# A change to a kernel

A Trainium2 kernel in raw Bass. Each change is traced through the code before it is run; then its result is given, and at the end why.

## The inputs

From the reference program:

~~~python
kernel_name = 'mk_gnn_resnorm_d1_gnn_r8_82d4e1'
~~~

The reference program's inputs, by name, type and shape:

~~~text
x: float32 [12500, 128]
src: int32 [200000]
dst: int32 [200000]
edge_attr_42: float32 [200000, 42]
edge_weight: float32 [200000]
node_vec: float32 [12500]
L0_gnn_w_rel1: float32 [10, 128, 128]
L0_gnn_root1: float32 [128, 128]
L0_gnn_b1: float32 [128]
L0_gnn_w_rel2: float32 [10, 128, 128]
L0_gnn_root2: float32 [128, 128]
L0_gnn_b2: float32 [128]
~~~

## The kernel

This version passes the check below. Parts that the changes do not touch are left out, as marked.

~~~python
import concourse.bass as bass
from concourse import mybir
from contextlib import ExitStack
F32 = mybir.dt.float32
BF16 = mybir.dt.bfloat16
I32 = mybir.dt.int32
U32 = mybir.dt.uint32
ALU = mybir.AluOpType
ACT = mybir.ActivationFunctionType
AX = mybir.AxisListType
N = 12500
E = 200000
C = 128
R = 10
MSG = 42
TYPE0 = 16
P = 128
GT = 8
# ... lines 19 to 22 left out
W = 96
U = 4
# ... lines 25 to 45 left out
def general_path(nc, ctx, branch_sems, x, src, dst, edge_attr, w_rel1, root1, b1, w_rel2, root2, b2, out, table1, table2,
# ... lines 47 to 49 left out
    with mem:
        def sb(name, shape, dt=F32):
            return mem.enter_context(nc.sbuf_tensor("g_" + name, shape, dt))
# ... lines 53 to 107 left out
        S = room[:, 0:2 * GT * W].rearrange("p (q j w) -> p q j w", q=2, j=GT)
# ... lines 109 to 158 left out
        agg_ready = sem("agg_ready")
# ... lines 160 to 185 left out
        def load_attr(eng, i, last=False, done=None):
# ... lines 187 to 275 left out
        def general_sp(sp):
# ... lines 277 to 337 left out
            def fin_io(u, last, first):
                if not first:
# ... lines 340 to 363 left out
        def general_act(act):
            a_ = nc.scalar
            def take_xt(b, q, n, used):
                act.wait_ge(xt_ready, b + 1)
                if used is not None:
                    act.wait_ge(root_ready, used)
                a_.copy(h_s[:, q, 0:n], ps_xt[q][:, 0:n]).then_inc(xt_done, 1)
            def take_block(l, u, q, n, first=False):
                b = u * 2 + q
                bt = b + l * NBLOCK
                for k, (o, w) in enumerate(YCHUNK):
                    act.wait_ge(y_ready, bt * 3 + (k + 1))
                    if not first:
# ... lines 377 to 389 left out
            for q in range(2):
                take_block(0, 0, q, P, first=True)
# ... lines 392 to 407 left out
            def next_indices(l, i, s):
                act.wait_ge(agg_ready, i * U + (l * NGROUP + s + 1))
# ... lines 410 to 472 left out
        def general_pe(pe):
            t_ = nc.tensor
            def turn_x(w, r, n=P, first=False):
# ... lines 476 to 478 left out
                if not first:
# ... lines 480 to 494 left out
            turn_x(0, 0, first=True)
            turn_x(0, 1, first=True)
# ... lines 497 to 547 left out
            def aggregate(l, i, s):
# ... lines 549 to 551 left out
                for j in range(GT):
                    last = t_.matmul(sums, lhsT=rows[:, s, j, :], rhs=S[:, s % 2, j, :],
                                     start=(j == 0), stop=(j == GT - 1))
                last.then_inc(agg_ready, 1)
# ... lines 556 to 619 left out
        def general_dve(dve):
# ... lines 621 to 665 left out
            G_ = NGROUP
# ... lines 667 to 675 left out
            first = row_min[:, 0:G_].rearrange("a (i u) -> a i u", u=U)[:, :, 0]
            link(v_.tensor_tensor(row_tmp[:, LAG:TURNS], first[:, LAG:TURNS], turn_min[:, LAG:TURNS], ALU.is_ge))
# ... lines 678 to 691 left out
            def bc1(ap, n, w):
                return ap.rearrange("p (u w) -> p u w", u=1).to_broadcast([P, n, w])
            def make_hit(slot, g):
                return v_.tensor_tensor(hit[:, slot, :, :], bc1(iota_w[:, :], GT, W), bc(tiles(rel_t, g), GT, W),
                                        ALU.is_equal)
            def make_hit_typ(slot, g):
                return v_.tensor_tensor(hit_typ[:, slot, :, :], bc1(iota_r[:, :], GT, R), bc(tiles(typ_t, g), GT, R),
# ... lines 699 to 701 left out
            def make_types(turn, chain, before, used, again=False):
                cols = bass.ds(turn * (U * GT), U * GT)
                def step(n, ins):
                    ins.then_inc(chain, 1)
                    dve.wait_ge(chain, before + (n + 1))
# ... lines 707 to 709 left out
                dve.sem_inc(used, 1)
                step(2, v_.tensor_tensor(ahit[:, :, :], ahit[:, :, :], bc1(rev_r[:, :], U * GT, R), ALU.mult))
# ... lines 712 to 763 left out
            def make_S(i, s):
                return v_.tensor_tensor(S[:, s % 2, :, :], hit[:, s, :, :], bc(tiles(c_t, i * U + s), GT, W),
                                        ALU.mult)
            def add_sums(l, i, s):
                g = i * U + s
                base = dve.value_load(row_base[0:1, bass.ds(g, 1)], min_val=0, max_val=N - 1)
                dve.wait_ge(agg_ready, g + (l * NGROUP + 1))
# ... lines 771 to 776 left out
            with dve.Fori(0, TURNS) as i:
                for s in range(U):
# ... lines 779 to 789 left out
                    make_S(i, s).then_inc(S_ready, 1)
# ... lines 791 to 887 left out
            for start, end, behind in SPANS:
                with dve.Fori(start, end) as i:
                    for s in range(U):
# ... lines 891 to 893 left out
                        make_S(i, s).then_inc(S_ready, 1)
# ... lines 895 to 916 left out
TILES = -(-E // P)
LAPS = 14
HALVES = 2 * LAPS
OCTS = 7
HT = OCTS * GT
HQ = HT // 4
HN = 448
RN = 2 * HN
TPAD = HALVES * HT
QUADS = TPAD // 4
CHUNKS = -(-TILES // P)
FULLT = E // P
HALFT = E - FULLT * P
NATF = (CHUNKS - 1) * P
START = (0, 5, 12, 19)
WIDE = (13, 16, 18, 20)
WN = 20
TCOL = R * WN
QWIN = START[3] + WIDE[3]
USED = (R + 1) * QWIN
RING = RN + QWIN
HE = HT * P
NH = HN // 4
ENDN = N - (HALVES - 1) * HN
ENDE = E - (HALVES - 1) * HE
ENDP = ENDE // HT
ENDJ = ENDE - ENDP * HT
SHORT = TPAD - TILES
REALQ = -(-TILES // 4)
EARLY = 192
# ... lines 947 to 952 stand in the diff
assert 0 < ENDN <= HN and ENDN % 4 == 0 and TPAD >= TILES and SHORT < GT
PE_ = mybir.EngineType.PE
DVE_ = mybir.EngineType.DVE
IN_RANGE = "the flag that chooses this path is computed from the same rows and bounds them"
def gnn_kernel(nc, x, src, dst, edge_attr, w_rel1, root1, b1, w_rel2, root2, b2, out, table1, table2,
               type_row, row_scratch):
    ctx = ExitStack()
    with ctx:
        def sb(name, shape, dt=F32):
            return ctx.enter_context(nc.sbuf_tensor(name, shape, dt))
        def ps(name, shape=(P, 512)):
            return ctx.enter_context(nc.psum_tensor(name, list(shape), F32))
        def sem(name):
            return ctx.enter_context(nc.semaphore(name))
        consts_done = sem("consts_done")
        small_set = sem("small_set")
        pad_set = sem("pad_set")
        first_in = sem("first_in")
        src_in = sem("src_in")
        dst_in = sem("dst_in")
        next_in = sem("next_in")
        quads_in = sem("quads_in")
        nat_ready = sem("nat_ready")
# ... lines 976 to 988 left out
        rows_in = [sem(f"rows_in{k}") for k in range(OCTS)]
# ... lines 990 to 1002 left out
        S_ready = [sem(f"S_ready{o}") for o in range(OCTS)]
        agg_ready = [sem(f"agg_ready{o}") for o in range(OCTS)]
        added = [[sem(f"added{o}_{h}") for h in range(2)] for o in range(OCTS)]
# ... lines 1006 to 1035 left out
        z_mid = sem("z_mid")
        z_sq = sem("z_sq")
        z_var = sem("z_var")
        z_std = sem("z_std")
        z_rstd = sem("z_rstd")
        o_ready = sem("o_ready")
        NCONST = 9
        branch_sems = [attr_max, attr_used, attr_rev, typ_ready, typ_saved, typ_in, typ_turned, comb_ready, typ_taken,
                       comb_saved, comb_in, idx_a, idx_b, *S_ready, *agg_ready, *added[0], *added[1], *added[2],
                       *added[3], *added[4], *added[5], *added[6], fold_read, fold_done, cnt_ready, cnt_saved, cnt_in,
                       *bc_ready, *rc_step, *scaled, ring_zeroed, x_in_done, x_end_in, xt_turned, xt_ready, xt_in, root_done,
                       out_ready, outT_taken, back_turned, h_ready, hT_saved, rows_saved, z_ready, z_sum, z_mid, z_sq,
                       z_var, z_std, z_rstd, o_ready]
        general_pool, general_sp, general_act, general_pe, general_dve = general_path(
            nc, ctx, branch_sems, x, src, dst, edge_attr, w_rel1, root1, b1, w_rel2, root2, b2, out, table1, table2,
            type_row, row_scratch)
        ident = sb("ident", [P, P])
        iota_c = sb("iota_c", [P, TCOL + WN])
        rev_r = sb("rev_r", [P, R])
        p4 = sb("p4", [P, 32])
        base4 = sb("base4", [P, P])
        sel = sb("sel", [CROWS, R, P], BF16)
        zero_f = sb("zero_f", [P, 1])
# ... lines 1059 to 1068 stand in the diff
        base_s = sb("base_s", [P, CHUNKS])
        small = sb("small", [P, 2 * CHUNKS])
        place = sb("place", [P, 4])
        good_p = sb("good_p", [P, 4])
        sorted_p = sb("sorted_p", [P, 1])
        idx_0 = sb("idx_0", [P, GT], U32)
# ... lines 1075 to 1082 stand in the diff
        attr = sb("attr", [P, 2, HT, MSG])
        amax = sb("amax", [P, HT])
        ahit = sb("ahit", [P, HT, R])
        typ_p = sb("typ_p", [P, HT])
# ... lines 1087 to 1093 stand in the diff
        ring = sb("ring", [P, R + 1, RING])
# ... lines 1095 to 1101 stand in the diff
        x_end = sb("x_end", [LATE // 2, 2, C])
        xt_s = sb("xt_s", [P, HN])
        outT = sb("outT", [P, 4 * C])
        h_s = sb("h_s", [NH, 4, C])
        z_s = sb("z_s", [NH, 4, C])
        o_s = h_s
        stat = sb("stat", [NH, 4, 4])
        z_end = sb("z_end", [LATE // 2, 4, C])
        stat_end = sb("stat_end", [LATE // 2, 4, 4])
        spare = attr[:, 0, :, :].rearrange("p t m -> p (t m)")
        outT_end = spare[:, 0:ENDN]
        h_early = spare[0:EARLY // 2, 512:512 + 2 * C].rearrange("p (c d) -> p c d", c=2)
        sq_s = spare[0:NH, 768:768 + 4 * C].rearrange("p (c d) -> p c d", c=4)
        sq_end = spare[0:LATE // 2, 1280:1280 + 2 * C].rearrange("p (c d) -> p c d", c=2)
        rc_f = [z[0:R, :, :].rearrange("p c d -> p (c d)") for z in (z_s, z_end)]
        ps_agg = [ps(f"ps_agg{q}", (P, 2, 512)) for q in range(2)]
        ps_bc = ps("ps_bc", (P, 2, 512))
        ps_out = ps("ps_out")
        ps_iota = ps("ps_iota")
        tp_bank = [ps_agg[q // 2][:, q % 2, :] for q in range(4)]
        late_bc = [ps_bc[:, 0, :], ps_bc[:, 1, :], ps_agg[1][:, 1, :], ps_agg[0][:, 0, :], ps_agg[0][:, 1, :]]
        late_out, late_back = ps_agg[1][:, 0, :], ps_bc[:, 0, :]
        htab, h_ahead = table2[0:N, :], table1[0:N, :]
# ... lines 1125 to 1143 left out
        def is_(b, what):
            return isinstance(b, int) and b == what
        def bc(ap, n, w):
            return ap.rearrange("p (n u) -> p n u", u=1).to_broadcast([P, n, w])
        def bc1(ap, n, w):
            return ap.rearrange("p (u w) -> p u w", u=1).to_broadcast([P, n, w])
        def nodes_of(b):
            return ENDN if is_(b, HALVES - 1) else HN
# ... lines 1152 to 1158 left out
        def quads_of(b, o):
            return 1 if is_(b, HALVES - 1) and o == OCTS - 1 else 2
        assert REALQ == QUADS - 1
        blk = ctx.enter_context(nc.Block())
        @blk.gpsimd
        def _(pool):
# ... lines 1165 to 1178 left out
            for tile, step, count in ((half_row, HN, HALVES), (lap_row, RN, LAPS)):
                g_.iota(tile[:].rearrange("a (l q) -> a l q", l=count), pattern=[[step, count], [0, QUADS // count]],
# ... lines 1181 to 1189 left out
            for o in range(1, OCTS):
# ... lines 1191 to 1197 left out
            with pool.If(fast > 0):
                for l in range(2):
# ... lines 1200 to 1202 left out
                    for b, before, with_it, par, past in halves(pool, l):
                        if l == 0 and is_(b, 0):
                            continue
                        for o in range(OCTS):
                            if o in (0, 4):
                                pool.wait_ge(idx_b if o else idx_a, before)
                                if not isinstance(b, int):
                                    pool.sem_inc(held, 1)
                            if l and is_(b, 0) and o == AHEAD:
                                pool.wait_ge(rows_saved, 16 * PARTS)
                            pool.wait_ge(agg_ready[o], before)
                            if not isinstance(b, int):
                                pool.sem_inc(held, 1)
                            for j in range(GT - SHORT if is_(b, HALVES - 1) and o == OCTS - 1 else GT):
                                gather(l, o, j, idx_s[:, par, o * GT + j:o * GT + j + 1],
                                       h_ahead if is_(b, 0) and o < AHEAD else htab)
        @blk.sync
        def _(sp):
            def load_natural(ap, nat, done):
                tile = nat[:, :, :].bitcast(I32)
                sp.dma_start(tile[:, 0:CHUNKS - 1, 0:P], ap[0:NATF * P].rearrange("(k p c) -> p k c", p=P, c=P)
                             ).then_inc(done, 16)
                sp.dma_start(tile[0:FULLT - NATF, CHUNKS - 1, 0:P],
                             ap[NATF * P:FULLT * P].rearrange("(p c) -> p c", c=P)).then_inc(done, 16)
                sp.dma_start(tile[FULLT - NATF:FULLT - NATF + 1, CHUNKS - 1, 0:HALFT],
                             ap[FULLT * P:E].rearrange("(p c) -> p c", p=1)).then_inc(done, 16)
            def load_attr(b, par):
                if is_(b, HALVES - 1):
# ... lines 1231 to 1254 left out
            with sp.If(fast > 0):
# ... lines 1256 to 1288 left out
                for b, before, with_it, par, past in halves(sp, 0, singly=2):
                    last = is_(b, HALVES - 1)
                    if isinstance(b, int):
                        nth, times = with_it + 1, with_it * 16 + 16
                    else:
                        nth, times = sp.snap(with_it + 1), sp.snap(with_it * 16 + 16)
                    if not (isinstance(b, int) and b >= HALVES - 2):
                        sp.wait_ge(attr_used, with_it)
                        hold(b)
                        load_attr(b + 2, par)
                    if not last:
                        sp.wait_ge(typ_turned, with_it)
                        turn_typ(b + 1, nth, times)
                    if not is_(b, 0):
                        sp.wait_ge(xt_turned, before)
# ... lines 1304 to 1310 left out
                    if not is_(b, 0):
                        save_counts(b - 1, before)
                        save_part(b - 1, 0, HN, before, h_s)
# ... lines 1314 to 1327 left out
                for b, before, with_it, par, past in halves(sp, 1, singly=1):
                    n = nodes_of(b)
                    if not (isinstance(b, int) and b < 2):
                        save_out(b - 2, 0, HN, sp.snap(before - (HALVES + 1)) if not isinstance(b, int) else b - 1, o_s)
# ... lines 1332 to 1338 left out
                    if not is_(b, 0):
                        sp.wait_ge(z_ready, sp.snap(before - HALVES) if not isinstance(b, int) else b)
                        hold(b)
                    load_x(b, EARLY if is_(b, END) else HN)
# ... lines 1343 to 1348 left out
        def _(act):
# ... lines 1350 to 1353 left out
            act.dma_start(first_q[0:1, 0:REALQ - 1].bitcast(I32),
# ... lines 1355 to 1357 left out
            act.dma_start(first_q[0:1, REALQ - 1:REALQ].bitcast(I32), dst[e:e + 1].rearrange("(a b) -> a b", a=1)
                          ).then_inc(quads_in, 16)
            after = nat_d[:, :, P:P + 1].bitcast(I32)
            act.dma_start(after[:, 0:CHUNKS - 1, :],
# ... lines 1362 to 1364 left out
            act.dma_start(after[0:more, CHUNKS - 1, :],
                          dst[(NATF + 1) * P:FULLT * P].rearrange("(p c) -> p c", c=P)[:, 0:1],
                          allow_slow_non_contiguous=True).then_inc(next_in, 16)
            act.dma_start(after[more:more + 1, CHUNKS - 1, :], dst[FULLT * P:FULLT * P + 1].rearrange("(a b) -> a b", a=1)
# ... lines 1369 to 1381 left out
            with act.If(fast > 0):
# ... lines 1383 to 1392 left out
                def take_xt(b, before, with_it):
                    n = nodes_of(b)
                    act.wait_ge(xt_turned, with_it)
                    if not is_(b, 0):
                        act.wait_ge(root_done, before)
# ... lines 1398 to 1434 left out
                for l in range(2):
                    for b, before, with_it, par, past in halves(act, l):
                        last = is_(b, END)
# ... lines 1438 to 1442 left out
                        if not (l == 1 and last):
                            if not (l == 0 and is_(b, 0)):
                                act.wait_ge(agg_ready[6], before)
# ... lines 1446 to 1448 left out
                            if l == 1 or last:
                                act.wait_ge(S_ready[6], before)
# ... lines 1451 to 1456 left out
                        if l == 0 and not is_(b, 0):
                            take_xt(b - 1, prev, before)
                        if not (l == 1 and known and b >= HALVES - 2):
                            act.wait_ge(agg_ready[3], with_it)
# ... lines 1461 to 1463 left out
                        if not is_(b, 0):
                            if not last:
                                clear(1 - par, HN, past)
                            if l == 0:
                                saved = None if is_(b, 1) else (prev * 16 if known else act.snap(prev * 16))
                                take_out(l, b - 1, 0, HN, None if is_(b, 1) else prev, past, saved)
                                take_rows(b - 1, HN, past, saved, h_s)
                            else:
                                take_out(l, b - 1, 0, HN, prev, past, PARTS * 16 if is_(b, 1) else None)
                                made = b if known else act.snap(before - HALVES)
# ... lines 1474 to 1476 left out
                        if l == 0 and not last:
                            act.wait_ge(comb_ready, with_it + 1 if known else act.snap(with_it + 1))
# ... lines 1479 to 1501 left out
        def _(pe):
            t_ = nc.tensor
            pe.wait_ge(consts_done, NCONST)
            def turn(nat, n):
                for q, bank in enumerate(tp_bank):
                    if n:
                        pe.wait_ge(turn_taken, q + 1)
                    for c in range(min(4, CHUNKS - 4 * q)):
# ... lines 1510 to 1514 left out
            t_.matmul(ps_out[:, 0:CHUNKS], lhsT=base4[:, :], rhs=nat_d[:, :, 0], start=True, stop=True
                      ).then_inc(base_turned, 1)
            pe.wait_ge(nat_ready, 3)
            turn(nat_r, 1)
            pe.wait_ge(nat_ready, 4)
            t_.transpose(ps_bc[0:1, 0, 0:P], sorted_p[:, 0:1], ident[:, :]).then_inc(row_turned, 1)
            pe.wait_ge(flags_done, 1)
            fast = pe.value_load(flag_i[0:1, 0:1], min_val=0, max_val=1)
            with pe.If(fast < 1):
                pe.wait_ge(clean, 1)
                general_pe(pe)
            with pe.If(fast > 0):
                def hold(b):
                    if not isinstance(b, int):
                        pe.sem_inc(held, 1)
                def turn_types(made, times, b=0):
                    pe.wait_ge(typ_in, times)
                    if made is not None:
                        pe.wait_ge(scaled[4], made)
                    hold(b)
                    t_.transpose(ps_bc[:, 0, 0:HT], typ_n[:, :], ident[0:HT, 0:HT]).then_inc(typ_turned, 1)
                def aggregate(l, b, par, o, h):
                    bank = ps_agg[(par + o) % 2][:, h, :]
                    used = (R + 1 - l) * QWIN
                    t_.matmul(bank[:, 0:used], lhsT=zero_b[:, 0:P], rhs=zero_b[:, 0:used], start=True, stop=False)
                    sums = bank[:, 0:R * QWIN].rearrange("p (r n) -> p r n", n=QWIN)
                    for j in range(4):
# ... lines 1542 to 1548 stand in the diff
                            ins = t_.matmul(bank[:, R * QWIN + lo:R * QWIN + lo + w],
                                            lhsT=hit_typ[:, par, t * R:t * R + P], rhs=hit[:, par, t, 0:w],
                                            start=False, stop=(j == 3))
                    if h == quads_of(b, o) - 1:
                        ins.then_inc(agg_ready[o], 1)
                def spread(l, k, made, counts):
                    if k == 0:
                        pe.wait_ge(*((cnt_ready, made) if l == 0 else (cnt_in, counts)))
                    else:
                        pe.wait_ge(scaled[k - 1], made)
                    for c in range(2):
                        ins = t_.matmul(ps_bc[:, c, 0:HN], lhsT=sel[:, 2 * k + c, :], rhs=rc_b[:, 0:HN],
                                        start=True, stop=True)
                    ins.then_inc(bc_ready[k], 1)
                def spread_part(l, lo, n, k, made, bank, free):
                    if l == 0:
                        pe.wait_ge(cnt_ready, made)
                    else:
                        pe.wait_ge(cnt_in, HALVES * 16)
                    pe.wait_ge(*free)
                    for c in range(2):
                        ins = t_.matmul(bank[:, c * n:(c + 1) * n], lhsT=sel[:, 2 * k + c, :],
                                        rhs=rc_b[:, lo:lo + n], start=True, stop=True)
                    ins.then_inc(bc_ready[k], 1)
                def spread_late(l, k):
                    early, late, sums = l * PARTS + END + 1, (l + 1) * PARTS, (l + 1) * HALVES
                    free = ((scaled[4], early), (scaled[3], early), (added[4][1], sums), (added[5][0], sums),
                            (added[5][1], sums))
# ... lines 1577 to 1598 left out
                def transform(l, lo, n, what, made, bank=ps_out):
                    for r in what:
# ... lines 1601 to 1603 left out
                        else:
                            if r % 2 == 0:
                                pe.wait_ge(scaled[r // 2], made)
                            ins = t_.matmul(bank[:, 0:n], lhsT=wall[l][:, r, :], rhs=mean[:, r, lo:lo + n],
# ... lines 1608 to 1639 left out
                for l in range(2):
# ... lines 1641 to 1644 left out
                    for b, before, with_it, par, past in halves(pe, l):
                        known = isinstance(b, int)
                        last = is_(b, END)
                        n = l * HALVES
                        landed = with_it * P if known else pe.snap(with_it * P)
                        some = not is_(b, 0)
                        prev = past - 1 if known else pe.snap(past - 1)
                        if known:
                            done, times = before - n, (before - n) * 16
                        elif l:
                            done = pe.snap(before - HALVES)
                            times = pe.snap(done * 16)
                        else:
                            done, times = before, pe.snap(before * 16)
                        for o in range(OCTS):
                            pe.wait_ge(S_ready[o], with_it)
                            if o == OCTS - 1 and (l or last):
                                gone = SHORT * 16 * (l + last)
                                pe.wait_ge(rows_in[o], landed - gone if known else pe.snap(landed - gone))
                            elif l and is_(b, 0) and o < AHEAD:
                                pe.wait_ge(rows_mended, o + 1)
                                if o + 1 < AHEAD:
                                    rows_of_late(o + 1)
                            else:
                                pe.wait_ge(rows_in[o], landed)
                            for h in range(quads_of(b, o)):
                                aggregate(l, b, par, o, h)
                                if some and (o, h) in SPREADS:
                                    spread(l, SPREADS[o, h], past, times)
                                types = END_TYPES if last else TYPES
                                if some and (o, h) in types:
                                    if o == 2 and h == 0:
                                        if l == 0:
                                            pe.wait_ge(xt_ready, before)
                                        else:
                                            pe.wait_ge(xt_in, times)
                                            if not is_(b, 1):
                                                pe.wait_ge(z_ready, done - 1 if known else pe.snap(done - 1))
                                    transform(l, 0, HN, types[o, h], past)
                                if some and (o, h) == ((3, 1) if last else (4, 1)):
                                    turn_back(0, HN, past)
                                if last and (o, h) == (3, 1):
                                    first_part(l, past)
                                if last and (o, h) == (4, 0):
                                    turn_back(0, EARLY, past + 1)
                                if last and l:
                                    for k in {(4, 1): (0, 1), (5, 0): (2,), (5, 1): (3, 4)}.get((o, h), ()):
                                        spread_late(l, k)
                            if l == 0 and o == 0 and some:
                                pe.wait_ge(x_in_done, times)
                                if not is_(b, 1):
                                    pe.wait_ge(h_ready, prev)
                                turn_x(x_in, 0, HN).then_inc(xt_turned, 1)
                            if l == 0 and o == 5 and not last:
                                turn_types(before if some else None,
                                           with_it * 16 + 16 if known else pe.snap(with_it * 16 + 16), b)
                            if l == 0 and o == 0 and some:
                                pe.wait_ge(typ_taken, with_it)
# ... lines 1703 to 1706 left out
                    pe.wait_ge(added[OCTS - 1][0], (l + 1) * HALVES)
# ... lines 1708 to 1711 left out
        def _(dve):
# ... lines 1713 to 1718 left out
            v_.memset(nat_s[:, CHUNKS - 1, :].bitcast(I32), 0).then_inc(pad_set, 1)
            v_.memset(nat_d[:, CHUNKS - 1, :].bitcast(I32), int(PADDST)).then_inc(pad_set, 1)
            v_.memset(first_q[:, :].bitcast(I32), N).then_inc(pad_set, 1)
# ... lines 1722 to 1736 left out
            by_half = [row[:, :].rearrange("a (b q) -> a b q", q=HQ) for row in (low_row, high_row)]
            link(v_.memset(low_row[:, :], 0.0))
            link(v_.memset(high_row[:, :], float(RN - QWIN)))
# ... lines 1740 to 1743 left out
            link(v_.tensor_scalar(rising[:, 0, 0:32], p4[:, :], 0.0, None, ALU.is_ge))
            link(v_.scalar_tensor_tensor(out=rising[:, 0, 0:32], in0=p4[:, :], scalar=4.0, in1=rising[:, 0, 0:32],
                                         op0=ALU.is_lt, op1=ALU.mult))
            link(v_.tensor_tensor(rising[:, 0, 0:32], rising[:, 0, 0:32], p4[:, :], ALU.mult))
            link(v_.tensor_reduce(out=m, in_=rising[:, 0, 0:32], op=ALU.add, axis=AX.X))
            link(v_.tensor_scalar(tmp, m, 1.0, 2.0, ALU.is_ge, ALU.mult))
            link(v_.scalar_tensor_tensor(out=shift, in0=m, scalar=-7.0, in1=tmp, op0=ALU.mult, op1=ALU.add))
            link(v_.tensor_scalar(shift, shift, float(TCOL), None, ALU.add))
            link(v_.tensor_scalar(tmp, m, -1.0, 0.0, ALU.add, ALU.max))
            link(v_.scalar_tensor_tensor(out=end, in0=m, scalar=3.0, in1=tmp, op0=ALU.mult, op1=ALU.subtract))
            link(v_.tensor_scalar(end, end, float(TCOL + WIDE[0]), None, ALU.add))
# ... lines 1755 to 1759 left out
            link(v_.tensor_copy(small[:, 0:CHUNKS], ps_out[:, 0:CHUNKS]))
            link(v_.scalar_tensor_tensor(out=base_s[:, :], in0=small[:, 0:CHUNKS], scalar=PADDST / 2,
                                         in1=small[:, 0:CHUNKS], op0=ALU.is_lt, op1=ALU.mult))
            link(v_.scalar_tensor_tensor(out=nat_r[:, :, :], in0=nat_d[:, :, 0:P], scalar=shift,
                                         in1=bc(base_s[:, :], CHUNKS, P), op0=ALU.add, op1=ALU.subtract))
            dve.sem_inc(nat_ready, 1)
            link(v_.tensor_tensor(rising, nat_d[:, :, 1:P + 1], nat_d[:, :, 0:P], ALU.is_ge))
            link(v_.tensor_reduce(out=good_p[:, 0:1], in_=mean[:, :, :].rearrange("p r n -> p (r n)")[:, 0:CHUNKS * P],
                                  op=ALU.min, axis=AX.X))
            link(v_.scalar_tensor_tensor(out=small[:, 0:CHUNKS], in0=nat_d[:, :, 0], scalar=PADDST / 2,
                                         in1=nat_d[:, :, P - 1], op0=ALU.is_ge, op1=ALU.add))
            link(v_.tensor_tensor(small[:, 0:CHUNKS], small[:, 0:CHUNKS], nat_d[:, :, 0], ALU.is_gt))
            link(v_.tensor_reduce(out=good_p[:, 1:2], in_=small[:, 0:CHUNKS], op=ALU.min, axis=AX.X))
            link(v_.tensor_scalar(small[:, 0:CHUNKS], nat_r[:, :, 0], float(TCOL), None, ALU.is_ge))
            link(v_.tensor_reduce(out=good_p[:, 2:3], in_=small[:, 0:CHUNKS], op=ALU.min, axis=AX.X))
# ... lines 1775 to 1789 left out
            link(v_.tensor_copy(first_q[:, :], first_q[:, :].bitcast(I32)))
            u0, u1, u2 = (row_u[:, k * QUADS:(k + 1) * QUADS] for k in range(3))
            link(v_.tensor_tensor(u0, first_q[:, :], half_row[:, :], ALU.subtract))
            link(v_.tensor_tensor(u1, u0, low_row[:, :], ALU.is_ge))
            link(v_.tensor_reduce(out=flag[:, 0:1], in_=u1, op=ALU.min, axis=AX.X))
            link(v_.tensor_tensor(u1, u0, high_row[:, :], ALU.is_le))
            link(v_.tensor_reduce(out=flag[:, 1:2], in_=u1, op=ALU.min, axis=AX.X))
            link(v_.tensor_tensor(u0, first_q[:, :], lap_row[:, :], ALU.subtract))
# ... lines 1798 to 1807 left out
            link(v_.tensor_copy(ps_iota[:, 0:TCOL + WN], iota_c[:, :]))
# ... lines 1809 to 1822 left out
            with dve.If(fast > 0):
                def hold(b):
                    if not isinstance(b, int):
                        dve.sem_inc(held, 1)
                def make_types(par, landed, nth, saved):
                    a = attr[:, par, :, TYPE0:TYPE0 + R]
                    dve.wait_ge(attr_in[par], landed)
                    v_.tensor_reduce(out=amax[:, :], in_=a, op=ALU.max, axis=AX.X).then_inc(attr_max, 1)
                    dve.wait_ge(attr_max, nth)
                    v_.tensor_tensor(ahit[:, :, :], a, bc(amax[:, :], HT, R), ALU.is_equal).then_inc(attr_used, 1)
                    dve.wait_ge(attr_used, nth)
                    v_.tensor_tensor(ahit[:, :, :], ahit[:, :, :], bc1(rev_r[:, :], HT, R), ALU.mult
                                     ).then_inc(attr_rev, 1)
                    dve.wait_ge(attr_rev, nth)
                    if saved is not None:
                        dve.wait_ge(typ_saved, saved)
                    v_.tensor_reduce(out=typ_p[:, :], in_=ahit[:, :, :], op=ALU.max, axis=AX.X).then_inc(typ_ready, 1)
                def take_types(b, par, nth, saved):
                    cols = bass.ds(b * HT, HT)
                    dve.wait_ge(typ_turned, nth)
                    if saved is not None:
                        dve.wait_ge(comb_saved, saved)
                        hold(b)
                    v_.scalar_tensor_tensor(out=comb_b[:, par, :], in0=ps_bc[:, 0, 0:HT], scalar=-float(WN),
                                            in1=rel_t[:, cols], op0=ALU.mult, op1=ALU.add).then_inc(comb_ready, 1)
                    v_.tensor_tensor(hit_typ[:, par, 0:HT * R].rearrange("p (j r) -> p j r", r=R),
# ... lines 1849 to 1858 stand in the diff
                    planes = R + 1 - l
                    dve.wait_ge(agg_ready[o], with_it)
                    for h in range(quads_of(b, o)):
                        if h or o:
                            dve.wait_ge(added[o if h else o - 1][1 - h], with_it)
                        elif not (l == 0 and is_(b, 0)):
                            dve.wait_ge(added[OCTS - 1][1], before)
                        win = ring[:, 0:planes, bass.ds(pos[2 * o + h], QWIN)]
                        v_.tensor_tensor(win, ps_agg[(par + o) % 2][:, h, 0:planes * QWIN]
                                         .rearrange("p (r n) -> p r n", n=QWIN), win, ALU.add
                                         ).then_inc(added[o][h], 1)
                    if quads_of(b, o) == 1:
                        dve.wait_ge(added[o][0], with_it)
                        dve.sem_inc(added[o][1], 1)
                def fold(l, l_first, before, with_it):
                    over, begin = ring[:, :, RN:RING], ring[:, :, 0:QWIN]
                    dve.wait_ge(added[1][1], with_it)
                    v_.tensor_tensor(begin, begin, over, ALU.add).then_inc(fold_read, 2)
                    dve.wait_ge(fold_read, before)
                    v_.memset(over, 0.0).then_inc(fold_done, 2)
                    dve.wait_ge(fold_done, before)
                def reciprocals(par, lo, n, made, last_made, saved):
                    f0, f1 = (f[:, 0:n] for f in rc_f)
# ... lines 1882 to 1898 left out
                def scale(b, par, lo, n, k, prev, made, bank=None):
# ... lines 1900 to 1904 left out
                    v_.tensor_tensor(mean[:, 2 * k:2 * k + 2, lo:lo + n], counts,
# ... lines 1906 to 1932 left out
                    v_.reciprocal(st[0:p, 3, 0:c], st[0:p, 2, 0:c]).then_inc(z_rstd, 1)
                    dve.wait_ge(z_rstd, nth)
                    if saved is not None:
                        dve.wait_ge(rows_saved, saved)
                    hold(b)
                    v_.tensor_tensor(to, z, st[0:p, 3, 0:c].rearrange("p (c u) -> p c u", u=1)
                                     .to_broadcast([p, c, C]), ALU.mult).then_inc(o_ready, 1)
                def find_late(o):
                    ids, more = late_hits[o % 2]
                    dve.wait_ge(late_src, 16 * max(o + 1, 2))
                    for c, hits in ((1, more), (0, ids)):
                        ins = v_.tensor_scalar(hits, ids.bitcast(I32), p4[0:LATE // 2, 0:1],
                                               float(N - LATE + c * (LATE // 2)), ALU.subtract, ALU.is_equal)
                        if c:
                            ins.then_inc(late_src_read, 1)
                            dve.wait_ge(late_src_read, o + 1)
                    ins.then_inc(late_hit, 1)
                def mend_rows(o):
                    dve.wait_ge(rows_in[o], (HALVES + 1) * P)
                    dve.wait_ge(late_rows, o + 1)
                    have = rows[:, o, :, :].rearrange("p (u j) c -> p u (j c)", u=2)
                    v_.tensor_tensor(have, ps_bc[:, :, :], have, ALU.add).then_inc(rows_mended, 1)
                dve.wait_ge(ring_clear, 1)
# ... lines 1956 to 1962 stand in the diff
                        dve.sem_inc(fold_done, 2)
                        mend_rows(0)
                    for b, before, with_it, par, past in halves(dve, l):
                        known = isinstance(b, int)
                        last = is_(b, HALVES - 1)
                        some = not is_(b, 0)
                        _, pos = nc.values_load_multi_w_load_instructions(
                            pos_i[0:1, bass.ds(b * HQ, HQ)], engines=(DVE_,), min_val=0, max_val=RN - 1,
                            skip_runtime_bounds_check_because=IN_RANGE)
                        prev = past - 1 if known else dve.snap(past - 1)
                        nth = before - HALVES if known else (dve.snap(before - HALVES) if l else None)
                        end = l * PARTS + END + 1
                        for o in range(OCTS):
                            if l == 0 and o == OCTS - 1 and not last:
                                take_types(b + 1, 1 - par, with_it + 1 if known else dve.snap(with_it + 1),
                                           None if is_(b, 0) else before)
                            if last and o == 4:
                                if l == 1:
# ... lines 1981 to 1998 stand in the diff
                                dve.wait_ge(ring_zeroed, before)
                            if l == 1 and last and o == 5:
                                normalise(END - 1, HN, END, (end - 2) * 16)
                                centre(END, EARLY, END + 1, END, end, (x_in_done, 2 * HALVES * 16))
                                spread_of(EARLY, END + 1)
                                normalise(END, EARLY, END + 1, None, to=z_s)
                            if l == 0 and last and o == 5:
                                for k in range(2):
                                    find_late(k)
                            if l == 1 and is_(b, 0) and o + 1 < AHEAD:
                                if o + 1 >= 2:
                                    find_late(o + 1)
                                mend_rows(o + 1)
                            add_sums(l, b, par, o, pos, before, with_it)
                            if some and o == 0 and l == 0:
                                dve.wait_ge(added[0][1], with_it)
                                reciprocals(1 - par, 0, HN, past, None if is_(b, 1) else prev,
                                            None if is_(b, 1) else (prev * 16 if known else dve.snap(prev * 16)))
                            if some and o in (1, 2):
                                scale(b, 1 - par, 0, HN, 2 * o - 1, None, past)
                            if some and o == 1 and par == 0:
                                fold(l, None, before, with_it)
                            if last and o == 3 and l == 0:
                                dve.wait_ge(added[3][1], with_it)
                                reciprocals(1, 0, EARLY, end, end - 1, END * 16)
                            if l == 0 and o == 2 and not last:
                                if known:
                                    landed = 16 * ((b + 1) // 2 + 1) + (16 if b + 1 == END else 0)
                                else:
                                    landed = dve.snap((before + par) * 8 + 16)
                                make_types(1 - par, landed, with_it + 1 if known else dve.snap(with_it + 1),
                                           with_it * 16 if known else dve.snap(with_it * 16))
                            if l == 1 and some:
                                if o == 0 and not is_(b, 1):
                                    normalise(b - 2, HN, nth - 1 if known else dve.snap(nth - 1),
                                              (past - 2) * 16 if known else dve.snap(past * 16 - 32))
                                elif o == 5 and not last:
                                    centre(b - 1, HN, nth, None if is_(b, 1) else (nth - 1 if known else dve.snap(nth - 1)),
                                           past, (x_in_done, before * 16 if known else dve.snap(before * 16)))
                                elif o == (4 if last else 6):
                                    spread_of(HN, nth)
                    late = end + 1
                    dve.wait_ge(added[OCTS - 1][1], (l + 1) * HALVES)
                    if l == 0:
                        reciprocals(1, EARLY, LATE, late, end, END * 16)
                    for k in range(5):
# ... lines 2045 to 2051 stand in the diff
                        dve.wait_ge(z_std, END + 2)
                        v_.reciprocal(stat_end[:, 3, 0:2], stat_end[:, 2, 0:2]).then_inc(z_rstd, 1)
                        dve.wait_ge(z_rstd, END + 2)
                        for c in range(2):
                            v_.tensor_tensor(z_end[:, c, :], z_end[:, c, :],
                                             stat_end[:, 3, c:c + 1].to_broadcast([LATE // 2, C]), ALU.mult
                                             ).then_inc(o_ready, 1)
_INS = ['x', 'src', 'dst', 'edge_attr_42', 'L0_gnn_w_rel1', 'L0_gnn_root1', 'L0_gnn_b1',
        'L0_gnn_w_rel2', 'L0_gnn_root2', 'L0_gnn_b2']
def kernel(**inputs):
    import numpy as _np
    import concourse.bacc as _bacc
    from concourse import mybir as _mybir
    from concourse.bass_utils import run_bass_kernel_spmd as _run
    nc = _bacc.Bacc("TRN2", target_bir_lowering=False, num_devices=1)
    arrays, args = {}, []
    for name in _INS:
        a = _np.ascontiguousarray(inputs[name])
        arrays[f"in_{name}_dram"] = a
        args.append(nc.dram_tensor(f"in_{name}_dram", a.shape, _mybir.dt.from_np(a.dtype), kind="ExternalInput").ap())
    out = nc.dram_tensor("out_0_dram", (N, C), F32, kind="ExternalOutput").ap()
    table1 = nc.dram_tensor("table1", (N * R, C), F32, kind="Internal").ap()
    table2 = nc.dram_tensor("table2", (N * R, C), F32, kind="Internal").ap()
    type_row = nc.dram_tensor("type_row", (NGROUP, GE), F32, kind="Internal").ap()
# ... lines 2076 to 2079 left out
~~~

## The check

Each version is built for the chip and then run in the instruction-level simulator with its race detector on. The run must end, and the outputs must be finite and agree with the reference within bounds. A version can fail by a data race, a semaphore race, a deadlock, NaN or inf, wrong values, a read of memory that it has not written, or a refusal by the build. The simulator fills memory that was never written with NaN and refuses most reads of bytes that still belong to an earlier tile.

## Change 1, to the kernel above

~~~diff
--- before.py
+++ after.py
@@ -947,6 +947,7 @@
 LATE = ENDN - EARLY
 AHEAD = 3
 PARTS = HALVES + 1
+PLACE = (0, 1, 2, 3, 0, 1, 2)
 BAND = 32
 CROWS = 2 * BAND + R
 assert LATE > 0 and LATE % 4 == 0
@@ -1059,10 +1060,6 @@
         zero_b = sb("zero_b", [P, USED + 1], BF16)
         eps = sb("eps", [P, 1])
         bias = [sb(f"bias{l}", [P, 1]) for l in range(2)]
-        half_row = sb("half_row", [1, QUADS])
-        lap_row = sb("lap_row", [1, QUADS])
-        low_row = sb("low_row", [1, QUADS])
-        high_row = sb("high_row", [1, QUADS])
         nat_s = sb("nat_s", [P, CHUNKS, P])
         nat_d = sb("nat_d", [P, CHUNKS, P + 1])
         nat_r = nat_s
@@ -1075,8 +1072,6 @@
         idx_t = sb("idx_t", [P, TPAD], U32)
         rel_t = sb("rel_t", [P, TPAD])
         comb_all = sb("comb_all", [P, TPAD])
-        first_q = sb("first_q", [1, QUADS])
-        row_u = sb("row_u", [1, 3 * QUADS])
         pos_i = sb("pos_i", [1, QUADS], I32)
         flag = sb("flag", [1, 8])
         flag_i = sb("flag_i", [1, 1], I32)
@@ -1087,7 +1082,8 @@
         typ_n = sb("typ_n", [HT, P])
         idx_s = sb("idx_s", [P, 2, HT], U32)
         rows = sb("rows", [P, OCTS, GT, C])
-        S = sb("S", [P, 2, GT, TCOL])
+        S = sb("S", [P, 4, GT, TCOL])
+        first_q = S[0:1, 3, :, :].rearrange("a j c -> a (j c)")[:, 0:QUADS]
         comb_b = sb("comb_b", [P, 2, HT])
         hit = sb("hit", [P, 2, HT, WN], BF16)
         hit_typ = sb("hit_typ", [P, 2, HT * R + P], BF16)
@@ -1095,7 +1091,11 @@
         mean = sb("mean", [P, R, HN])
         rc_b = sb("rc_b", [CROWS, HN], BF16)
         rc_m = sb("rc_m", [R, HN], BF16)
-        rising = mean[:, :, :].rearrange("p r n -> p (r n)")[:, 0:CHUNKS * P].rearrange("p (k c) -> p k c", c=P)
+        mean_f = mean[:, :, :].rearrange("p r n -> p (r n)")
+        rising = mean_f[:, 0:CHUNKS * P].rearrange("p (k c) -> p k c", c=P)
+        row_u = mean_f[0:1, CHUNKS * P:CHUNKS * P + 3 * QUADS]
+        half_row, lap_row, low_row, high_row = (
+            mean_f[0:1, CHUNKS * P + k * QUADS:CHUNKS * P + (k + 1) * QUADS] for k in range(3, 7))
         wall = [sb(f"wall{l}", [P, R, C]) for l in range(2)]
         root = [sb(f"root{l}", [P, C]) for l in range(2)]
         x_in = sb("x_in", [NH, 4, C])
@@ -1542,7 +1542,7 @@
                         jj = 4 * h + j
                         lo, w = START[j], WIDE[j]
                         ins = t_.matmul(sums[:, :, lo:lo + w], lhsT=rows[:, o, jj, :],
-                                        rhs=S[:, (par + o) % 2, jj, :].rearrange("p (r n) -> p r n", n=WN)[:, :, 0:w],
+                                        rhs=S[:, PLACE[o], jj, :].rearrange("p (r n) -> p r n", n=WN)[:, :, 0:w],
                                         start=False, stop=(j == 3 and l == 1))
                         if l == 0:
                             t = o * GT + jj
@@ -1849,10 +1849,10 @@
                                      bc(ps_bc[:, 0, 0:HT], HT, R), bc1(rev_r[:, :], HT, R), ALU.is_equal)
                     v_.tensor_tensor(hit[:, par, :, :], bc1(ps_iota[:, TCOL:TCOL + WN], HT, WN),
                                      bc(rel_t[:, cols], HT, WN), ALU.is_equal).then_inc(typ_taken, 1)
-                def make_S(par, o, used, sl):
+                def make_S(par, o, used):
                     if used is not None:
                         dve.wait_ge(used[0], used[1])
-                    v_.tensor_tensor(S[:, sl, :, :], bc1(ps_iota[:, 0:TCOL], GT, TCOL),
+                    v_.tensor_tensor(S[:, PLACE[o], :, :], bc1(ps_iota[:, 0:TCOL], GT, TCOL),
                                      bc(comb_b[:, par, o * GT:(o + 1) * GT], GT, TCOL), ALU.is_equal
                                      ).then_inc(S_ready[o], 1)
                 def add_sums(l, b, par, o, pos, before, with_it):
@@ -1956,7 +1956,8 @@
                 make_types(0, 16, 1, None)
                 take_types(0, 0, 1, None)
                 dve.wait_ge(comb_ready, 1)
-                make_S(0, 0, None, 0)
+                make_S(0, 0, None)
+                make_S(0, 1, None)
                 for l in range(2):
                     if l:
                         dve.sem_inc(fold_read, 2)
@@ -1981,18 +1982,19 @@
                                     centre(END - 1, HN, END, END - 1, past, (x_in_done, before * 16))
                                 for k in range(5):
                                     scale(b, 1, 0, EARLY, k, end - 1, end, ps_bc[:, k % 2, :])
-                            sl = (par + o + 1) % 2
-                            if o < OCTS - 1:
-                                used = (agg_ready[o - 1], with_it) if o else (agg_ready[OCTS - 1], before)
-                                make_S(par, o + 1, None if l == 0 and is_(b, 0) and o == 0 else used, sl)
-                            elif not last:
+                            if o < OCTS - 2:
+                                first = l == 0 and is_(b, 0) and o < 2
+                                make_S(par, o + 2, None if first else (agg_ready[o - 2], with_it) if o > 1 else
+                                       (agg_ready[(6, 3)[o]], before))
+                            elif o == OCTS - 1 and not last:
                                 if l == 1:
                                     fetched = (with_it - HALVES + 1) if known else dve.snap(with_it - (HALVES - 1))
                                     dve.wait_ge(comb_in, fetched)
                                 else:
                                     dve.wait_ge(comb_ready, with_it + 1 if known else dve.snap(with_it + 1))
                                 hold(b)
-                                make_S(1 - par, 0, (agg_ready[o - 1], with_it), sl)
+                                for k in range(2):
+                                    make_S(1 - par, k, (agg_ready[4 + k], with_it))
                             if some and o in (1, 2, 3):
                                 scale(b, 1 - par, 0, HN, 2 * o - 2, None if l == 0 and is_(b, 1) else prev, past)
                             if o == 5 and not (l == 0 and is_(b, 0)) and not (l == 1 and last):
@@ -2045,7 +2047,8 @@
                         scale(END, 1, EARLY, LATE, k, None, late, late_bc[k])
                     if l == 0:
                         dve.wait_ge(comb_in, 1)
-                        make_S(0, 0, (agg_ready[OCTS - 2], HALVES), 0)
+                        for k in range(2):
+                            make_S(0, k, (agg_ready[4 + k], HALVES))
                     else:
                         centre(END, LATE, END + 2, None, late, (x_end_in, 32), z_end, stat_end, x_end, late_back)
                         spread_of(LATE, END + 2, stat_end)
~~~

### Trace

1. The hunks, in order.
- `PLACE = (0, 1, 2, 3, 0, 1, 2)` is added, one S slot per octet.
- `half_row`, `lap_row`, `low_row`, `high_row` lose their own tensors.
- `first_q` and `row_u` lose theirs.
- `S` grows from 2 to 4 slots; `first_q` becomes a view of slot 3, partition 0.
- `row_u` and the four rows become views of `mean` after `rising`.
- PE reads `S[:, PLACE[o], jj, :]`.
- `make_S` writes `S[:, PLACE[o]]` and loses `sl`.
- The prologue makes octets 0 and 1.
- The loop makes octet `o + 2`; at `o == 6` it makes octets 0 and 1 of the next half.
- The turn between layers makes both octets 0 and 1.

2. Constants. `TILES` = 1563, `HT` = 56, `TPAD` = 28·56 = 1568, `QUADS` = 392, `CHUNKS` = 13, `TCOL` = 200, `HN` = 448.

3. Do the views fit? One S slot holds 8·200 = 1600 floats and `first_q` needs 392. `mean_f` holds 10·448 = 4480. `rising` takes 0..1664, `row_u` 1664..2840, and the four rows 2840..4408. None overlap, and 4408 < 4480. The reduction that reads `mean` directly stops at `CHUNKS * P` = 1664, so it still sees only `rising`.

4. Space. S grows from 12800 to 25600 bytes per partition. The eight row-lengths removed are 8·1568 = 12544 bytes, which a one-partition tensor also reserves on every partition. The net growth is 256 bytes. Nothing shows an overflow.

5. Operand legality. `first_q[:, :].bitcast(I32)`, `low_row[:, :].rearrange(...)` and `tile[:]` now act on access patterns, not tensors. The merged `a (j c)` of one slot is contiguous, and every offset is a multiple of 4 bytes. The same shape of view and bitcast is used on `nat[:, :, :]`. The partition start is 0 throughout, so no two SBUF inputs of a Vector instruction start in different quadrants.

6. Who writes and reads the moved rows? The Pool `iota` fills `half_row` and `lap_row`, DVE `memset` fills `low_row` and `high_row`, and DVE fills `first_q` with `N` before the Activation DMAs land. The waits around these are partly left out, but they are on unchanged names and counts. The question is when `mean` and S slot 3 receive their first main-path data. `mean` gets it from `scale`, guarded by `some`, hence at half 1. Slot 3 gets it from `make_S(par, 3)` at half 0, o = 1. Both are DVE writes inside `dve.If(fast > 0)`, after the linked row arithmetic. The printed readers of `first_q` are DVE instructions such as `u0 = first_q - half_row`, earlier on that in-order queue. Octets 0 and 1, made first, use slots 0 and 1. No printed overlap in time remains.

7. Half 0 of layer 0 (`before` = 0, `with_it` = 1). The prologue puts octets 0 and 1 in slots 0 and 1 after `comb_ready` 1. At o = 0 octet 2 goes to fresh slot 2, and at o = 1 octet 3 to slot 3, both with no wait because `first` is true. At o = 2 octet 4 goes to slot 0 and waits `agg_ready[0]` ≥ 1, its previous reader. At o = 3 octet 5 goes to slot 1 after `agg_ready[1]`; at o = 4 octet 6 goes to slot 2 after `agg_ready[2]`. At o = 5 nothing is made. At o = 6 next octet 0 takes slot 0 after `agg_ready[4]`, and next octet 1 takes slot 1 after `agg_ready[5]`. Each wait names the last reader of that slot.

8. A middle half, b = 10 in layer 0, `before` = 10. At o = 0 slot 2 was last read by octet 6 of half 9; `(6, 3)[0]` gives `agg_ready[6]` ≥ 10. At o = 1 slot 3 was last read by octet 3 of half 9; `agg_ready[3]` ≥ 10. Does the increment cover every read of the octet? It sits on the last matmul of the last quad (`h == quads_of(b, o) - 1`), and the Trainium skill's TensorE page states that MATMULs start and complete in program order. It therefore covers all eight reads.

9. Last half and the turn. At b = 27, o = 6 the branch is skipped by `not last`. `quads_of` is 1 there, so `agg_ready[6]` still rises once. After the loop, `comb_in` ≥ 1 and `agg_ready[4]`, `agg_ready[5]` ≥ 28 guard slots 0 and 1. Layer 1, half 0 has `before` = 28 and `first` false, so slots 2 and 3 wait on `agg_ready[6]` and `agg_ready[3]` ≥ 28. These are the right values.

10. Counts of `S_ready`. Octets 0 and 1 are each produced once in the prologue, once per non-last half, and once at the turn: 1 + 27 + 1 + 27 = 56. Octets 2 to 6 are produced once per half, also 56. PE waits `S_ready[o] >= with_it`, so each consumer meets its own production; all increments come from DVE.

11. Is `comb_b` read too early or overwritten too soon? Octet 1 of the next half is now read at o = 6. In layer 0 `take_types(b + 1, ...)` runs earlier in that iteration and `comb_ready` ≥ `with_it + 1` is awaited; in layer 1, `comb_in` ≥ b + 2. Octet 1 previously took no further wait on the fetch, so the whole half is covered by one count. For refilling the other parity, Activation waits `S_ready[6] >= before`; octet 6 is still the last S made in each half, and DVE is strict FIFO. The fetch instruction itself is left out.

12. Deadlock. Every new `agg_ready` wait was already met by an earlier `add_sums` on DVE: octets 0, 1, 2 before o = 2, 3, 4, octets 4 and 5 before o = 6, and the preceding half's 6 and 3. The new order adds no blocking wait and gives PE its operand earlier. The removed waits, `agg_ready[o - 1]`, were likewise already implied by `add_sums(o - 1)`, so no neighbour loses ordering.

13. PSUM. `make_S` still reads `ps_iota`, a bank of its own with no other user printed during the halves. The `hold(b)` before the pair remains, and each `make_S` carries one wait after it.

14. Weighing. The riskiest new access is the write of slot 3 over `first_q` in half 0 with no wait; the linked DVE arithmetic before `dve.If(fast > 0)` closes it. Slot reuse is closed by `(agg_ready[o - 2], with_it)`, `(agg_ready[(6, 3)[o]], before)` and `(agg_ready[4 + k], with_it)`, and at the turn by `(agg_ready[4 + k], HALVES)`. The residue is 256 bytes of space and unseen prelude lines. The forecast is a pass.

Verdict before the run: it passes the check (chance of passing: 87 in 100).

### Result

The version failed with a data race.

~~~text
PsumBankConflict: PSUM bank conflict (core 0): PE WRITE(ps_agg0) and the earlier DVE READ(ps_agg0) both use PSUM bank 0, partitions 0-31, and nothing orders them: the earlier instruction is DVE instruction #79 and engine PE is only synchronized with DVE instructions through #78.
Prior Instruction I-9969 : DVE TensorTensor out=[dt.float32@ring_set:R[DVE_tmp_9972][[10285, 128], [935, 11], [1, 39]]] in=[dt.float32@ps_agg0_set:[[1024, 128], [1, 429]], dt.float32@ring_set:R[DVE_tmp_9972][[10285, 128], [935, 11], [1, 39]]] op=AluOpType.add  update:S[added0_0]++1
Current Instruction I-5974 :  PE Matmult wait:S[rows_in2]>=128 out=[dt.float32@ps_agg0_set:[[1024, 128], [1, 429]]] in=[dt.bfloat16@zero_b_set:[[430, 128], [1, 429]], dt.bfloat16@zero_b_set:[[430, 128], [1, 128]]] start_tensor_calc=True stop_tensor_calc=False tile_size=(128, 128) tile_position=(0, 0) 
~~~

## Trying a fix

Octet 2's opening zero matmul (wait `rows_in2` >= 128) writes `ps_agg0`, while DVE #79, the add of octet 0 that raises `added0_0`, reads it; PE is synchronized with DVE only through #78. `ps_agg[(par + o) % 2]` repeats every two octets. Before the change, S of octet 2 was made at o = 1, after `add_sums` of octet 0, so `S_ready[2]` also released the bank. `make_S(par, o + 2, ...)` now precedes that add; its waits protect only S. Octets 2 to 6 lose this order, and octet 1 of the next half loses it against octet 6. Octet 0 keeps it: its S still follows the add of octet 5. PE must wait for the bank's previous adds; waiting there keeps S two octets ahead.

~~~diff
--- before.py
+++ after.py
@@ -1658,4 +1658,8 @@
                             done, times = before, pe.snap(before * 16)
                         for o in range(OCTS):
+                            if o > 1:
+                                pe.wait_ge(added[o - 2][1], with_it)
+                            elif o and (l or some):
+                                pe.wait_ge(added[OCTS - 1][1], before)
                             pe.wait_ge(S_ready[o], with_it)
                             if o == OCTS - 1 and (l or last):
~~~

`added[o - 2][1]` follows `added[o - 2][0]`, so one wait frees both banks. Each count rises once per half; the short octet raises its second one by `sem_inc`. Hence `with_it` and, for octet 1, `before` are exact, including 28 at the turn. The old order demanded the same adds, so no new cycle arises. No space is added. Remaining risks are left-out lines that leaned on the later `S_ready`, and one more register-valued wait inside the loop. Chance of passing: 83 in 100.

The patched version passed the check.

The run confirms that waiting on `added` cures the reported conflict; the octet 1 branch was not tested alone, and the patched version was not run on a chip. Inside the loop over the halves S stays as far ahead as the change put it: two octets, except octet 0 of the next half, which is made at `o == 6`, one octet ahead. The try's "two octets ahead" does not hold for that octet. Quad 0 also waits for the add of quad 1, which its own bank does not need, so that overlap is given up. At the turn the octet 1 wait is redundant, since `make_S(0, k, ...)` follows the layer's last adds.

## Why change 1 failed

The Trainium skill's PSUM page gives the rule: a TensorE write and a VectorE read of one bank and quadrant must not overlap, or the error is raised and data go wrong. Before the change, the in-order DVE queue gave that order through `S_ready[o]`. The page states that the hardware does not arbitrate or stall, so the collision can occur on a chip too; this version was not run on one.

The trace in hindsight. Step 12 went wrong at "no neighbour loses ordering". Its sentence that the new order "adds no blocking wait and gives PE its operand earlier" is true, but was taken as harmless. It checked the waits DVE performs, but not what DVE work a satisfied `S_ready[o]` proved to PE.

Step 10 treated `S_ready` as guarding only S. Step 13 looked for PSUM only at `ps_iota` and passed over `ps_agg`, whose accesses the changed schedule reorders. Its "no other user printed during the halves" is also false, though harmless: `take_types` reads `ps_iota` there, on the same DVE queue. Step 14 took over the gap when it named only 256 bytes and unseen prelude lines as the residue.

The printed code was enough: `aggregate` shows which bank each octet takes, and the diff shows `make_S` moving ahead of `add_sums`. Running half 0 by hand for PE, octets 0 to 2, would have shown it.

Slot reuse of S, the `S_ready` total of 56 and the 256-byte growth recount correctly.

To carry over. When a producer is moved earlier on its engine's queue, list everything its semaphore implied to the waiter, including earlier reads of other buffers on that queue. Here `S_ready[o]` was also what released the PSUM bank read two octets before.
